# A change to a kernel

A Trainium2 kernel in Tile for eight cores. Each change is traced through the code before it is run; then its result is given, and at the end why.

## The inputs

From the reference program:

~~~python
kernel_name = 'mk_sandwich_d1_jaxref_r8_c62636'
~~~

The reference program's inputs, by name, type and shape, before any split over the cores:

~~~text
L0_attn_x: bfloat16 [16, 512, 128]
L0_attn_W_q: bfloat16 [128, 128]
L0_attn_b_q: bfloat16 [128]
L0_attn_W_k: bfloat16 [128, 128]
L0_attn_b_k: bfloat16 [128]
L0_attn_W_v: bfloat16 [128, 128]
L0_attn_b_v: bfloat16 [128]
L0_attn_W_o: bfloat16 [128, 128]
L0_attn_b_o: bfloat16 [128]
L0_attn_rel_k_table: bfloat16 [5, 8]
L0_attn_rel_v_table: bfloat16 [5, 8]
L0_ffn_router_w: bfloat16 [8, 128]
L0_ffn_router_bias: bfloat16 [8]
L0_ffn_sw1: bfloat16 [128, 256]
L0_ffn_sw3: bfloat16 [128, 256]
L0_ffn_sw2: bfloat16 [256, 128]
L0_ffn_ew1: bfloat16 [8, 128, 128]
L0_ffn_ew2: bfloat16 [8, 128, 128]
~~~

## The kernel

This version passes the check below. Parts that the changes do not touch are left out, as marked.

~~~python
import concourse.bass as bass
from concourse import mybir
FP32 = mybir.dt.float32
BF = mybir.dt.bfloat16
AF = mybir.ActivationFunctionType
ALU = mybir.AluOpType
AX = mybir.AxisListType
H = 16
NE = 8
SCALE = 8.0 ** -0.5
EPS = 1e-5
LIMIT = 70.0
def input_shard_spec():
    return {"L0_attn_x": (("core_a", "core_b", "hbm"), None, None)}
def kernel(tc, ins, outs):
    nc = tc.nc
    out = outs[0]
    g = {k.replace("L0_attn_", "").replace("L0_ffn_", ""): v for k, v in ins.items()}
    from contextlib import ExitStack
    with ExitStack() as st:
        cpool = st.enter_context(tc.sbuf_pool(name="const", bufs=1))
        wk = st.enter_context(tc.sbuf_pool(name="work", bufs=3))
        ppool = st.enter_context(tc.sbuf_pool(name="probs", bufs=12))
        big = st.enter_context(tc.psum_pool(name="big", bufs=4))
        accp = st.enter_context(tc.psum_pool(name="accp", bufs=1))
        misc = st.enter_context(tc.psum_pool(name="misc", bufs=1))
        dpool = st.enter_context(tc.tile_pool(name="dram", bufs=1, space=bass.MemoryType.DRAM))
        def C(shape, dt, name):
            return cpool.tile(shape, dt, name=name)
# ... lines 30 to 38 left out
        def load_x(lo, n):
            t = lo % 4
            nc.sync.dma_start(out=xt[:, lo // 4, 128 * t:128 * (t + n)].rearrange("p (t d) -> p t d", d=128),
                              in_=xv[:, lo // 4, t:t + n, :])
        def xtile(b, t):
            return xt[:, b, 128 * t:128 * t + 128]
# ... lines 45 to 75 left out
        def bias_columns():
            ps_c = misc.tile([128, 32], FP32, name="ps_c", tag="p0")
            nc.tensor.matmul(ps_c[:, 16:26], lhsT=tabx[:].rearrange("p h d -> p (h d)"),
                             rhs=ident[0:10, 0:10], start=True, stop=True)
            nc.tensor.matmul(ps_c[:, 8:11], lhsT=rowb[:], rhs=ident[0:3, 0:3], start=True, stop=True)
            nc.vector.tensor_copy(out=cols[:, 16:26], in_=ps_c[:, 16:26])
            nc.vector.tensor_copy(out=cols[:, 8:11], in_=ps_c[:, 8:11])
            nc.vector.tensor_scalar(out=kb3[:], in0=cols[:, 16:19], scalar1=cols[:, 9:10], scalar2=None, op0=ALU.add)
        def router_columns():
            ps_r = misc.tile([128, NE], FP32, name="ps_r", tag="p0")
            nc.tensor.matmul(ps_r[:], lhsT=rowr[:], rhs=ident[0:NE, 0:NE], start=True, stop=True)
            nc.vector.tensor_copy(out=cols[:, 0:8], in_=ps_r[:])
        rwT, vb3, kd = cols[:, 0:8], C([128, 3], FP32, "vb3"), C([128, 3], FP32, "kd")
        vb = C([128, H, 8], FP32, "vb")
        def late_constants():
            nc.gpsimd.tensor_tensor(out=vb[:], in0=bv_rep[:].rearrange("p (h d) -> p h d", d=8),
                                    in1=rv0_rep[:].unsqueeze(1).to_broadcast([128, H, 8]), op=ALU.add)
# ... lines 93 to 95 left out
        ew1 = C([128, NE, 128], BF, "ew1")
# ... lines 97 to 104 left out
        sel = C([128, NE, 128], BF, "sel")
# ... lines 106 to 111 left out
        def early_constants():
            nc.gpsimd.memset(ones[:], 1.0)
            nc.gpsimd.tensor_copy(out=identf[:], in_=ident[:])
            nc.gpsimd.tensor_copy(out=bones[:], in_=hm[:].unsqueeze(2).to_broadcast([128, H, 8]))
            nc.gpsimd.memset(pnum[:], 0.0)
            nc.gpsimd.affine_select(out=pnum[:, :, 0:8], in_=pnum[:, :, 0:8], pattern=[[-8, H], [-1, 8]],
                                    compare_op=ALU.not_equal, fill=1.0, base=0, channel_multiplier=1)
            nc.gpsimd.memset(pden[:], 0.0)
            nc.gpsimd.tensor_scalar(out=pden[:, :, 8], in0=hm[:], scalar1=0.125, scalar2=0.0, op0=ALU.mult, op1=ALU.add)
        def sel_constant():
            for e in range(NE):
                nc.gpsimd.tensor_copy(out=sel[:, e, :], in_=ident[:, e:e + 1].to_broadcast([128, 128]))
        def later_constants():
            nc.sync.dma_start(out=w["W_o"][:], in_=g["W_o"][:, :])
            nc.sync.dma_start(out=bo_rep[:], in_=g["b_o"][:].partition_broadcast(128))
            xp = g["x"][:, :, :].rearrange("b (u p i) d -> b u p i d", u=2, p=128, i=2)
            for j in range(4):
                nc.sync.dma_start(out=xt2[:, j, :, :], in_=xp[j // 2, j % 2])
            nc.sync.dma_start(out=rb_rep[:], in_=g["router_bias"][:].partition_broadcast(128))
            nc.sync.dma_start(out=sw1[:], in_=g["sw1"][:, :])
            nc.sync.dma_start(out=sw3[:], in_=g["sw3"][:, :])
            nc.sync.dma_start(out=sw2[:], in_=g["sw2"][:, :].rearrange("(c p) d -> p c d", p=128))
            nc.sync.dma_start(out=ew1[:], in_=g["ew1"][:, :, :].rearrange("e p h -> p e h"))
            nc.sync.dma_start(out=ew2[:], in_=g["ew2"][:, :, :].rearrange("e p h -> p e h"))
        def rel_columns():
            nc.vector.tensor_scalar(out=vb3[:], in0=cols[:, 21:24], scalar1=cols[:, 10:11], scalar2=None, op0=ALU.add)
            nc.vector.tensor_scalar(out=kd[:], in0=cols[:, 16:19], scalar1=cols[:, 16:17], scalar2=None,
                                    op0=ALU.subtract)
        def last_constants():
            nc.gpsimd.tensor_scalar(out=bos[:], in0=bo_rep[:], scalar1=1.0 / 128, scalar2=0.0, op0=ALU.mult, op1=ALU.add)
            nc.gpsimd.tensor_scalar(out=rb2[:], in0=rb_rep[:], scalar1=2.0, scalar2=0.0, op0=ALU.mult, op1=ALU.add)
            nc.gpsimd.tensor_scalar(out=sw2h[:], in0=sw2[:], scalar1=0.5, scalar2=0.0, op0=ALU.mult, op1=ALU.add)
        def rstd_of(mv, n, name):
            r = wk.tile([128, n], FP32, name=name + "_r")
            nc.vector.tensor_scalar(out=mv[:, :, 1], in0=mv[:, :, 1], scalar1=EPS, scalar2=None, op0=ALU.add)
            nc.gpsimd.tensor_tensor(out=r[:], in0=mv[:, :, 1], in1=neghalf[:, 0:n], op=ALU.pow)
            return r
        def ln_stats(srcs, name):
            n = len(srcs)
            stt = wk.tile([128, n, 6], FP32, name=name + "_st")
            mv = wk.tile([128, n, 2], FP32, name=name + "_mv")
            for i, s in enumerate(srcs):
                nc.vector.bn_stats(out=stt[:, i, :], in_=s)
            for i in range(n):
                nc.vector.bn_aggr(out=mv[:, i, :], in_=stt[:, i, :])
            return mv, rstd_of(mv, n, name)
        xnT = C([128, 2, 512], BF, "xnT")
        QT = C([128, 2, 512], BF, "QT")
        K0 = C([128, 2, 512], BF, "K0")
        kpad = [C([128, H, 512], BF, f"kpad{b}") for b in range(2)]
        numT = C([128, 2, 512], BF, "numT")
        denT = C([128, 2, 512], BF, "denT")
        def head(b, t0, nt):
# ... lines 165 to 167 left out
            xn = wk.tile([128, nt, 128], BF, name="xn")
# ... lines 169 to 173 left out
            pt = misc.tile([128, nt, 128], BF, name="pt", tag="m")
# ... lines 175 to 178 left out
            pk = misc.tile([128, n], FP32, name="pk", tag="p0")
            nc.tensor.matmul(pk[:], lhsT=w["W_k"][:], rhs=xnT[:, b, lo:lo + n], start=True, stop=True)
            pq = misc.tile([128, n], FP32, name="pq", tag="p1")
# ... lines 182 to 190 left out
            pv = misc.tile([128, n], FP32, name="pv", tag="m")
# ... lines 192 to 194 left out
            def values():
                nc.vector.tensor_tensor(out=vaug[:, 4 * b + t0:4 * b + t0 + nt, :, 0:8],
                                        in0=pv[:].rearrange("p (t h d) -> p t h d", t=nt, d=8),
                                        in1=vb[:].unsqueeze(1).to_broadcast([128, nt, H, 8]), op=ALU.add)
# ... lines 199 to 210 left out
        def diag(b, lo, n):
            l1 = max(lo, 1)
            z = l1 - lo
            T = wk.tile([128, 2, n], BF, name="T")
# ... lines 215 to 221 left out
            pc = misc.tile([128, 2, n], FP32, name="pc", tag="m")
# ... lines 223 to 226 left out
            E = wk.tile([128, 2, n], BF, name="E")
# ... lines 228 to 230 left out
            pv = misc.tile([128, 2, n], FP32, name="pvd", tag="m")
            nc.tensor.matmul(pv[:, 0, :], lhsT=w["W_v"][:], rhs=xnT[:, b, lo:lo + n], start=True, stop=True)
            nc.tensor.matmul(pv[:, 1, z:n], lhsT=w["W_v"][:], rhs=xnT[:, b, l1 - 1:lo + n - 1], start=True, stop=True)
            t1 = wk.tile([128, n], BF, name="t1")
# ... lines 235 to 242 left out
            nc.vector.tensor_tensor(out=denT[:, b, lo:lo + n], in0=E[:, 0, :], in1=E[:, 1, :], op=ALU.add)
        units = [(0, 0, 2), (0, 256, 2), (1, 0, 2), (1, 256, 2)]
        def attn_steps(q0, nt, last=False):
            t0 = q0 // 128
            steps = []
            for gp in range(2):
                h8 = range(8 * gp, 8 * gp + 8)
                if nt == 1:
                    steps += [[(h, kb, q0, 128) for h in h8] for kb in range(t0, -1, -1)]
                    continue
                wide = [[(4 * hg + i, kb, q0, 256) for i in range(4)] for hg in (2 * gp, 2 * gp + 1)
                        for kb in range(t0 + 1)]
                tri = [[(h, t0 + 1, q0 + 128, 128) for h in h8]]
                steps += wide + tri
            if nt == 1:
                steps = [s for kb in range(t0 + 1) for s in (steps[kb], steps[t0 + 1 + kb])]
            if last:
                steps.sort(key=lambda s: -s[0][1])
            return [s[i * len(s) // 2:(i + 1) * len(s) // 2] for s in steps for i in range(2)]
        last_mask = [None]
        def scores(b, step):
            wd = step[0][3]
            S = big.tile([128, 512], FP32, name="S", tag="S")
            rel = step[0][2] - 128 * step[0][1]
            per = 512 // wd
            for i, (h, kb, q0, _) in enumerate(step):
                nc.tensor.matmul(S[:, i * wd:(i + 1) * wd], lhsT=kpad[b][:, h, 128 * kb:128 * kb + 128],
                                 rhs=QT[:, b, q0:q0 + wd], start=True, stop=True, skip_group_check=True)
            P = ppool.tile([128, 512], BF, name="P")
            ex = nc.scalar.activation(out=P[:], in_=S[:], func=AF.Exp, scale=SCALE)
            if rel <= 128:
                cut = min(wd, 129) if rel == 0 else 1
                Pb = P[:].rearrange("p (n w) -> p n w", w=wd)[:, :, 0:cut]
                last_mask[0] = nc.gpsimd.affine_select(out=Pb, in_=Pb, pattern=[[0, per], [1, cut]], compare_op=ALU.is_ge,
                                                       fill=0.0, base=rel - 2, channel_multiplier=-1)
            return P, ex
        def weigh(b, u0, step, P, acc, first):
            wd = step[0][3]
            for i, (h, kb, q0, _) in enumerate(step):
                for o in range(0, wd, 128):
                    nc.tensor.matmul(acc[:, (q0 + o - u0) // 128, h, :], lhsT=P[:, i * wd + o:i * wd + o + 128],
                                     rhs=vaug[:, 4 * b + kb, h, :], start=first, stop=False, skip_group_check=True)
                    first = False
        def finish_acc(b, q0, nt, acc):
            for qt in range(nt):
                q = q0 + 128 * qt
                nc.tensor.matmul(acc[:, qt, :, :], lhsT=numT[:, b, q:q + 128], rhs=pnum[:], start=False,
                                 stop=False, skip_group_check=True)
                nc.tensor.matmul(acc[:, qt, :, :], lhsT=denT[:, b, q:q + 128], rhs=pden[:], start=False,
                                 stop=(qt == nt - 1), skip_group_check=True)
            rc = wk.tile([128, nt, H], FP32, name="rc")
            O = wk.tile([128, nt, H, 8], BF, name="O")
            with tc.high_priority():
                nc.vector.reciprocal(out=rc[:], in_=acc[:, :, :, 8])
                nc.vector.tensor_tensor(out=O[:], in0=acc[:, :, :, 0:8],
                                        in1=rc[:].unsqueeze(3).to_broadcast([128, nt, H, 8]), op=ALU.mult)
            return O
        def transposed(src, nt, tag, dt=BF, idt=None):
            pt = misc.tile([128, nt, 128], dt, name="pt2", tag=tag)
            for i in range(nt):
                nc.tensor.transpose(pt[:, i, :], src[:, i, :], (idt or ident)[:])
            return pt
        def ptag(j):
            return "m" if j >= 3 else f"p{j % 2}"
        def silu(j, f):
            n, tag, xhT = 128 * units[j][2], ptag(j), f["xhT"]
            nt = units[j][2]
            gs = cpool.tile([128, 2, n], BF, name=f"gs{j}")
            cc = 2 // nt
            for c in range(0, 2, cc):
                p1 = misc.tile([128, 2, cc, n], FP32, name="p1", tag=tag)
                for k, ws in enumerate((sw1, sw3)):
                    for d in range(cc):
                        nc.tensor.matmul(p1[:, k, d, :], lhsT=ws[:, 128 * (c + d):128 * (c + d) + 128], rhs=xhT[:],
                                         start=True, stop=True)
                th = wk.tile([128, cc, n], BF, name="th")
                nc.scalar.activation(out=th[:], in_=p1[:, 0, :, :], func=AF.Tanh, scale=0.5)
                uu = wk.tile([128, cc, n], BF, name="uu")
                nc.vector.scalar_tensor_tensor(out=uu[:], in0=th[:], scalar=1.0, in1=p1[:, 0, :, :], op0=ALU.add,
                                               op1=ALU.mult)
                nc.vector.tensor_tensor(out=gs[:, c:c + cc, :], in0=uu[:], in1=p1[:, 1, :, :], op=ALU.mult)
            f["gs"] = gs
        def post(j, O, f, xres=None):
            b, q0, nt = units[j]
            n = 128 * nt
            tag = ptag(j)
            if xres is None:
                xres = xt2[:, j, :, :] if nt == 2 else xtile(b, q0 // 128).unsqueeze(1)
            pt = transposed(O[:].rearrange("p a h d -> p a (h d)"), nt, tag)
            OT = wk.tile([128, n], BF, name="OT")
            nc.vector.tensor_copy(out=OT[:], in_=pt[:].rearrange("p a c -> p (a c)"))
            yield
            pa = misc.tile([128, nt, 128], FP32, name="pa", tag=tag)
            for i in range(nt):
                nc.tensor.matmul(pa[:, i, :], lhsT=OT[:, i::nt], rhs=w["W_o"][:], start=True, stop=False)
                nc.tensor.matmul(pa[:, i, :], lhsT=ones[:], rhs=bos[:], start=False, stop=True)
            mv, r = ln_stats([pa[:, i, :] for i in range(nt)], "lna")
            yield
            x1 = cpool.tile([128, nt, 128], FP32, name=f"x1_{j}")
            for i in range(nt):
                nc.vector.scalar_tensor_tensor(out=x1[:, i, :], in0=pa[:, i, :], scalar=r[:, i:i + 1],
                                               in1=xres[:, i, :], op0=ALU.mult, op1=ALU.add)
            mr = cpool.tile([128, nt], FP32, name=f"mr_{j}")
            for i in range(nt):
                nc.vector.scalar_tensor_tensor(out=mr[:, i:i + 1], in0=mv[:, i, 0:1], scalar=-1.0, in1=r[:, i:i + 1],
                                               op0=ALU.mult, op1=ALU.mult)
            mv2, r2 = ln_stats([x1[:, i, :] for i in range(nt)], "lnb")
            yield
            xf = wk.tile([128, nt, 128], FP32, name="xf")
            for i in range(nt):
                nc.vector.tensor_scalar(out=xf[:, i, :], in0=x1[:, i, :], scalar1=mv2[:, i, 0:1],
                                        scalar2=r2[:, i:i + 1], op0=ALU.subtract, op1=ALU.mult)
            pt = transposed(xf, nt, tag, FP32, identf)
            xfT = wk.tile([128, n], FP32, name="xfT")
            (nc.vector.tensor_copy if j < 3 else nc.scalar.copy)(out=xfT[:], in_=pt[:].rearrange("p a c -> p (a c)"))
            xhT = cpool.tile([128, n], BF, name=f"xhT{j}")
            nc.vector.tensor_copy(out=xhT[:], in_=xfT[:] if j < 3 else pt[:].rearrange("p a c -> p (a c)"))
            yield
            pl = misc.tile([128, nt, NE], FP32, name="pl", tag=tag)
            for i in range(nt):
                nc.tensor.matmul(pl[:, i, :], lhsT=xfT[:, 128 * i:128 * i + 128], rhs=rwT[:], start=True, stop=True)
            t = wk.tile([128, nt, NE], FP32, name="t")
            nc.scalar.activation(out=t[:], in_=pl[:], func=AF.Tanh, scale=0.5)
            ss = wk.tile([128, nt, NE], FP32, name="ss")
            nc.vector.tensor_tensor(out=ss[:], in0=t[:], in1=rb2[:].unsqueeze(1).to_broadcast([128, nt, NE]), op=ALU.add)
            s = wk.tile([128, nt, NE], FP32, name="s")
            nc.vector.tensor_scalar(out=s[:], in0=t[:], scalar1=0.5, scalar2=0.5, op0=ALU.mult, op1=ALU.add)
            m8 = wk.tile([128, nt, 8], FP32, name="m8")
            for i in range(nt):
                nc.vector.max(out=m8[:, i, :], in_=ss[:, i, :])
            den = wk.tile([128, nt], FP32, name="den")
            sm = wk.tile([128, nt, NE], FP32, name="sm")
            for i in range(nt):
                nc.vector.scalar_tensor_tensor(out=sm[:, i, :], in0=ss[:, i, :], scalar=m8[:, i, 1:2], in1=s[:, i, :],
                                               op0=ALU.is_ge, op1=ALU.mult, accum_out=den[:, i:i + 1])
            yield
            alt = wk.tile([128, nt, 2], FP32, name="alt")
            for c, v in enumerate((0.5, 1e30)):
                nc.vector.tensor_scalar(out=alt[:, :, c], in0=den[:], scalar1=1e-9, scalar2=v, op0=ALU.is_le,
                                        op1=ALU.mult)
            de = wk.tile([128, nt], FP32, name="de")
# ... lines 384 to 386 left out
            ma = wk.tile([128, nt, NE], FP32, name="ma")
            cb = comb[j]
            for i in range(nt):
                nc.vector.tensor_scalar(out=ma[:, i, :], in0=ss[:, i, :], scalar1=m8[:, i, 1:2],
                                        scalar2=alt[:, i, 0:1], op0=ALU.is_ge, op1=ALU.mult)
            for i in range(nt):
                nc.vector.scalar_tensor_tensor(out=cb[:, i, 0:NE], in0=sm[:, i, :], scalar=de[:, i:i + 1],
                                               in1=ma[:, i, :], op0=ALU.mult, op1=ALU.add)
            yield
            cT = cpool.tile([128, n], BF, name=f"cT{j}")
            nc.vector.tensor_copy(out=cT[:], in_=transposed(cb, nt, tag)[:].rearrange("p a c -> p (a c)"))
            crep = None
            if j < 3:
                scr = dpool.tile([NE, n], BF, name=f"scr{j}")
                nc.sync.dma_start(out=scr[:], in_=cT[0:NE, :])
                crep = cpool.tile([128, NE, n], BF, name=f"crep{j}")
                nc.sync.dma_start(out=crep[:], in_=scr[:].partition_broadcast(128))
            f.update(x1=x1, mr=mr, xhT=xhT, cT=cT, crep=crep)
            if j < 3:
                yield
                silu(j, f)
        def ffn(j, f, res):
            b, q0, nt = units[j]
            n = 128 * nt
            x1, mr, xhT, cT, crep = [f[k] for k in ("x1", "mr", "xhT", "cT", "crep")]
            tag = ptag(j)
            G = wk.tile([128, NE, n], BF, name="G")
            if "gs" not in f:
                silu(j, f)
                yield
            ne = 512 // n
            for e0 in range(0, NE, ne):
                es = slice(e0, e0 + ne)
                pe = big.tile([128, ne, n], FP32, name="pe", tag="S")
                for e in range(ne):
                    nc.tensor.matmul(pe[:, e, :], lhsT=ew1[:, e0 + e, :], rhs=xhT[:], start=True, stop=True)
                hh = wk.tile([128, ne, n], BF, name="hh")
                nc.scalar.activation(out=hh[:], in_=pe[:], func=AF.Gelu)
                if crep is None:
                    pcb = misc.tile([128, ne, n], FP32, name="pcb", tag=f"p{(e0 // ne) % 2}")
                    for e in range(ne):
                        nc.tensor.matmul(pcb[:, e, :], lhsT=sel[:, e0 + e, :], rhs=cT[:], start=True, stop=True)
                    cbb = pcb
                    if e0 + ne <= NE // 2:
                        cbb = wk.tile([128, ne, n], BF, name="cbb")
                        nc.scalar.copy(out=cbb[:], in_=pcb[:])
                    nc.vector.tensor_tensor(out=G[:, es, :], in0=hh[:], in1=cbb[:], op=ALU.mult)
                else:
                    nc.vector.tensor_tensor(out=G[:, es, :], in0=hh[:], in1=crep[:, es, :], op=ALU.mult)
                if e0 + ne == NE // 2 or e0 + ne == NE:
                    yield
            gs = f["gs"]
            if j < 2:
                py = accp.tile([128, nt, 128], FP32, name="py", tag="acc")
            else:
                py = misc.tile([128, nt, 128], FP32, name="pyl", tag=tag)
            for i in range(nt):
                for c in range(2):
                    nc.tensor.matmul(py[:, i, :], lhsT=gs[:, c, 128 * i:128 * i + 128], rhs=sw2h[:, c, :],
                                     start=(c == 0), stop=False)
                for e in range(NE):
                    nc.tensor.matmul(py[:, i, :], lhsT=G[:, e, 128 * i:128 * i + 128], rhs=ew2[:, e, :],
                                     start=False, stop=(e == NE - 1))
            with tc.high_priority():
                mv, r = ln_stats([py[:, i, :] for i in range(nt)], "lnc")
            yield
            with tc.high_priority():
                k = wk.tile([128, nt], FP32, name="k")
                for i in range(nt):
                    nc.vector.scalar_tensor_tensor(out=k[:, i:i + 1], in0=mv[:, i, 0:1], scalar=r[:, i:i + 1],
                                                   in1=mr[:, i:i + 1], op0=ALU.mult, op1=ALU.subtract, reverse1=True)
                yy = wk.tile([128, nt, 128], FP32, name="yy")
                for i in range(nt):
                    nc.scalar.activation(out=yy[:, i, :], in_=py[:, i, :], func=AF.Identity, scale=r[:, i:i + 1],
                                         bias=k[:, i:i + 1])
                nc.gpsimd.tensor_tensor(out=res[:], in0=yy[:], in1=x1[:], op=ALU.add)
        bnd = C([128, 4], FP32, "bnd")
        prod = C([128, 1], BF, "prod")
        okmin = C([128, 1], BF, "okmin")
        unsafe = C([1, 1], mybir.dt.int32, "unsafe")
        def amax(o, i):
            nc.vector.tensor_reduce(out=o, in_=i, axis=AX.X, op=ALU.max, apply_absolute_value=True)
        def score_bound():
            nc.gpsimd.memset(xt[:, :, 512:516], 0.0)
            mx = C([128, 8], FP32, "mx")
            for i, src in enumerate((QT, K0)):
                for b in range(2):
                    amax(mx[:, 2 * i + b:2 * i + b + 1], src[:, b, :])
                    yield
                nc.vector.tensor_tensor(out=bnd[:, i:i + 1], in0=mx[:, 2 * i:2 * i + 1],
                                        in1=mx[:, 2 * i + 1:2 * i + 2], op=ALU.max)
            amax(bnd[:, 2:3], kd[:, 1:3])
            nc.vector.scalar_tensor_tensor(out=prod[:], in0=bnd[:, 1:2], scalar=bnd[:, 2:3], in1=bnd[:, 0:1],
                                           op0=ALU.add, op1=ALU.mult)
            yield
            pb = misc.tile([128, 1], FP32, name="pb", tag="m")
            nc.tensor.matmul(pb[:], lhsT=bones[:].rearrange("p h d -> p (h d)"), rhs=prod[:], start=True, stop=True)
            nc.vector.tensor_scalar(out=xt[:, 0, 512:513], in0=pb[:], scalar1=SCALE, scalar2=LIMIT, op0=ALU.mult,
                                    op1=ALU.is_le)
            yield
        def gather_inputs(cc):
            cc.remote_dma_broadcast_einops(xall[:], xt[:].rearrange("p b c -> p (b c)"), remote_sem=cc.sems[4],
                                           repeat="R p f -> S p R f")
            yield
        def judge(cc):
            cc.wait_inc(cc.sems[4], 16, acquire=[xall[:]])
            nc.vector.tensor_reduce(out=okmin[:], in_=xall[:, :, 512], axis=AX.X, op=ALU.min)
            pn = misc.tile([1, 1], FP32, name="pn", tag="m")
            nc.tensor.matmul(pn[:], lhsT=okmin[:], rhs=ones[:, 0:1], start=True, stop=True)
            nc.vector.tensor_scalar(out=unsafe[:], in0=pn[:], scalar1=127.5, scalar2=None, op0=ALU.is_lt)
        def true_max_path(sp):
            units.append((0, 0, 1))
            xr = xall[:].rearrange("p r c -> p (r c)")
            band = sp.tile([128, 3, 4, 512], BF, name="band")
            nc.gpsimd.memset(band[:], 0.0)
            for k, (op, fill) in enumerate(((ALU.not_equal, 1.0), (ALU.not_equal, 1.0), (ALU.is_ge, -1e30))):
                nc.gpsimd.affine_select(out=band[:, k], in_=band[:, k], pattern=[[128, 4], [-1, 512]], compare_op=op,
                                        fill=fill, base=-1 if k == 1 else 0, channel_multiplier=1)
            rv = sp.tile([128, 5, 8], BF, name="rv")
            nc.sync.dma_start(out=rv[:], in_=g["rel_v_table"][:, :].partition_broadcast(128))
            dv = sp.tile([128, 2, 8], FP32, name="dv")
            nc.vector.tensor_tensor(out=dv[:], in0=rv[:, 1:3, :], in1=rv[:, 0:1, :].to_broadcast([128, 2, 8]),
                                    op=ALU.subtract)
            kd2 = sp.tile([128, 2], BF, name="kd2")
            nc.vector.tensor_copy(out=kd2[:], in_=kd[:, 1:3])
            with tc.For_i(0, 16) as ib:
                xc = sp.tile([128, 4, 128], BF, name="xc")
                nc.vector.tensor_copy(out=xc[:].rearrange("p t d -> p (t d)"), in_=xr[:, bass.ds(ib * 516, 512)])
                mv, r = ln_stats([xc[:, i, :] for i in range(4)], "ln1")
                xn = sp.tile([128, 4, 128], BF, name="sxn")
                for i in range(4):
                    nc.vector.tensor_scalar(out=xn[:, i, :], in0=xc[:, i, :], scalar1=mv[:, i, 0:1],
                                            scalar2=r[:, i:i + 1], op0=ALU.subtract, op1=ALU.mult)
                xT = sp.tile([128, 512], BF, name="sxT")
                nc.vector.tensor_copy(out=xT[:], in_=transposed(xn, 4, "m")[:].rearrange("p a c -> p (a c)"))
                qk = sp.tile([128, 2, 512], BF, name="qk")
                for i, (wn, bias) in enumerate((("W_q", cols[:, 8:9]), ("W_k", kb3[:, 0:1]))):
                    pq = misc.tile([128, 512], FP32, name="spq", tag="p0")
                    nc.tensor.matmul(pq[:], lhsT=w[wn][:], rhs=xT[:], start=True, stop=True)
                    nc.vector.tensor_scalar(out=qk[:, i, :], in0=pq[:], scalar1=bias, scalar2=None, op0=ALU.add)
                pv = misc.tile([128, 4, 128], FP32, name="spv", tag="m")
                for i in range(4):
                    nc.tensor.matmul(pv[:, i, :], lhsT=xT[:, 128 * i:128 * i + 128], rhs=w["W_v"][:], start=True,
                                     stop=True)
                va = sp.tile([128, 4, 128], BF, name="va")
                nc.vector.tensor_tensor(out=va[:], in0=pv[:], in1=vb[:].rearrange("p h d -> p (h d)").unsqueeze(1)
                                        .to_broadcast([128, 4, 128]), op=ALU.add)
                yout = sp.tile([128, 4, 128], BF, name="yout")
                for qt in range(4):
                    O = sp.tile([128, 1, H, 8], BF, name="sO")
                    for h in range(H):
                        qm = wk.tile([128, 128], BF, name="qm")
                        nc.vector.tensor_scalar(out=qm[:], in0=qk[:, 0, 128 * qt:128 * qt + 128],
                                                scalar1=hm[:, h:h + 1], scalar2=None, op0=ALU.mult)
                        S = big.tile([128, 512], FP32, name="sS", tag="S")
                        nc.tensor.matmul(S[:], lhsT=qm[:], rhs=qk[:, 1, :], start=True, stop=True)
                        pc = misc.tile([128, 2], FP32, name="spc", tag="m")
                        nc.tensor.matmul(pc[:], lhsT=qm[:], rhs=kd2[:], start=True, stop=True)
                        s1 = sp.tile([128, 512], FP32, name="s1")
                        c2 = wk.tile([128, 2], FP32, name="c2")
                        nc.vector.tensor_copy(out=c2[:], in_=pc[:])
                        nc.vector.scalar_tensor_tensor(out=s1[:], in0=band[:, 0, qt, :], scalar=c2[:, 1:2], in1=S[:],
                                                       op0=ALU.mult, op1=ALU.add)
                        nc.vector.scalar_tensor_tensor(out=s1[:], in0=band[:, 1, qt, :], scalar=c2[:, 0:1],
                                                       in1=s1[:], op0=ALU.mult, op1=ALU.add)
                        nc.vector.tensor_tensor(out=s1[:], in0=s1[:], in1=band[:, 2, qt, :], op=ALU.add)
                        m = wk.tile([128, 1], FP32, name="smax")
                        nc.vector.tensor_reduce(out=m[:], in_=s1[:], axis=AX.X, op=ALU.max)
                        nc.vector.tensor_scalar(out=m[:], in0=m[:], scalar1=-SCALE, scalar2=None, op0=ALU.mult)
                        P = sp.tile([128, 4, 128], BF, name="sP")
                        den = wk.tile([128, 1], FP32, name="sden")
                        nc.scalar.activation(out=P[:].rearrange("p a c -> p (a c)"), in_=s1[:], func=AF.Exp,
                                             scale=SCALE, bias=m[:], accum_out=den[:])
                        pe = wk.tile([128, 2], FP32, name="spe")
                        for i in range(2):
                            nc.vector.scalar_tensor_tensor(out=s1[:], in0=P[:].rearrange("p a c -> p (a c)"),
                                                           scalar=1.0, in1=band[:, 1 - i, qt, :], op0=ALU.mult,
                                                           op1=ALU.mult, accum_out=pe[:, i:i + 1])
                        PT = sp.tile([128, 4, 128], BF, name="sPT")
                        nc.vector.tensor_copy(out=PT[:], in_=transposed(P, 4, "p0")[:])
                        pa = accp.tile([128, 8], FP32, name="spa", tag="acc")
                        for kb in range(4):
                            nc.tensor.matmul(pa[:], lhsT=PT[:, kb, :], rhs=va[:, kb, 8 * h:8 * h + 8],
                                             start=(kb == 0), stop=(kb == 3))
                        o1 = wk.tile([128, 8], FP32, name="so1")
                        nc.vector.scalar_tensor_tensor(out=o1[:], in0=dv[:, 0, :], scalar=pe[:, 0:1], in1=pa[:],
                                                       op0=ALU.mult, op1=ALU.add)
                        nc.vector.scalar_tensor_tensor(out=o1[:], in0=dv[:, 1, :], scalar=pe[:, 1:2], in1=o1[:],
# ... lines 575 to 583 left out
        res = [C([128, nt, 128], BF, f"res{j}") for j, (b, q0, nt) in enumerate(units)]
# ... lines 585 to 587 left out
        def zero_kpad1():
            for h in range(H):
                (nc.vector if h < 6 or 8 <= h < 11 else nc.gpsimd).memset(kpad[1][:, h, :], 0.0)
                yield
        def chain(*gens):
            for gen in gens:
                yield from gen
        def urgent(gen, offset=None):
            while True:
                with tc.high_priority(offset):
                    if next(gen, done) is done:
                        return
                yield
        def call(fn):
            fn()
            yield
        def advance(live):
            for e in list(live):
                if next(e[0], done) is done:
                    live.remove(e)
        heads = [head(0, 0, 2), head(0, 2, 2), head(1, 0, 4)]
        nc.gpsimd.memset(dmy[:], 0.0)
        nc.scalar.activation(out=dmy[:], in_=dmy[:], func=AF.Exp)
        zeros = zero_kpad1()
        with tc.manual_schedule(engines={mybir.EngineType.DVE}):
            for _ in range(8):
                next(zeros)
            next(heads[0])
            for _ in range(3):
                next(zeros)
            nc.gpsimd.memset(vaug[:, :, :, 8:9], 1.0)
            for _ in zeros:
                pass
            late_constants()
            next(heads[0])
            bias_columns()
            for _ in range(2):
                next(heads[0])
            next(heads[1])
            for _ in heads[0]:
                pass
            next(heads[1])
            next(heads[1])
        early_constants()
        def zero_combs():
            nc.gpsimd.memset(combs[:], 0.0)
        plan = [(j, s, i == 0, i == len(st) - 1) for j, (b, q0, nt) in enumerate(units)
                for st in [attn_steps(q0, nt, j == 3)] for i, s in enumerate(st)]
        begins = [next(k for k, p in enumerate(plan) if p[0] == j) for j in range(4)]
        def paced(gen):
            while True:
                with tc.issue_after(last_mask[0].ins):
                    if next(gen, done) is done:
                        return
                yield
        extra = [(0, call(later_constants)), (0, urgent(heads[1])),
                 (8, chain(call(rel_columns), diag(0, 0, 256))), (10, heads[2]), (13, call(router_columns)),
                 (11, paced(call(last_constants))), (13, paced(call(zero_combs))), (28, paced(call(sel_constant))),
                 (begins[1] + 10, diag(0, 256, 256)), (begins[2] - 8, diag(1, 0, 256)),
                 (begins[3] - 4, diag(1, 256, 256))]
        LAG = 4
        live, held, acc = [], {}, None
        def share(cc, j):
            cc.remote_dma_broadcast_einops(every[j][:], res[j][:].rearrange("p a d -> p (a d)"),
                                           remote_sem=cc.sems[j], repeat="R p f -> S p R f")
            cc.wait_inc(cc.sems[j], 16, acquire=[every[j][:]])
            yield
        with tc.collective(replica_groups=[list(range(8))], shared_outs=[e[:] for e in every + [xall]],
                           sems=5) as cc:
            for k in range(len(plan) + LAG):
                if k < len(plan):
                    j, step, _, _ = plan[k]
                    held[k] = scores(units[j][0], step)
                if k == len(plan) - 1:
                    le = held[k][1]
                    with tc.issue_after(le.ins):
                        nc.scalar.activation(out=dmy[:], in_=dmy[:], func=AF.Gelu)
                if k >= LAG:
                    j, step, first, last = plan[k - LAG]
                    b, q0, nt = units[j]
                    if first:
                        acc = accp.tile([128, nt, H, 9], FP32, name="acc", tag="acc")
                    weigh(b, q0, step, held.pop(k - LAG)[0], acc, first)
                    if last:
                        live.append((post(j, finish_acc(b, q0, nt, acc), f[j]), 2))
                live += [(gen, 1) for at, gen in extra if at == k]
                if k == 44:
                    live.append((chain(score_bound(), gather_inputs(cc)), 1))
                for e in list(live):
                    if (k % 2 or e[1] == 2) and next(e[0], done) is done:
                        live.remove(e)
            judge(cc)
            with tc.issue_after(le.ins):
                last = [urgent(gen) for gen, _ in live[-1:]]
                live[-1] = (last[0], 1)
                rest = chain(*[chain(ffn(j, f[j], res[j]), share(cc, j)) for j in range(3)])
                while live:
                    advance(live)
                    next(rest, None)
                    next(rest, None)
                live = [(rest, 1), (chain(urgent(ffn(3, f[3], res[3])), share(cc, 3)), 1)]
                while live:
                    advance(live)
        oA = out[:, :, :].rearrange("(r b) (u p i) d -> b u p r (i d)", r=8, u=2, p=128, i=2)
        for j in range(4):
            nc.sync.dma_start(out=oA[j // 2, j % 2], in_=every[j][:])
        flag = nc.values_load(unsafe[:], min_val=0, max_val=1)
        with tc.If(flag != 0):
            with tc.sbuf_pool(name="slow", bufs=1) as sp:
                true_max_path(sp)
~~~

## The check

Each version is built for the chip and then run in the instruction-level simulator with its race detector on. The run must end, and the outputs must be finite and agree with the reference within bounds. A version can fail by a data race, a semaphore race, a deadlock, NaN or inf, wrong values, a read of memory that it has not written, or a refusal by the build. The simulator fills memory that was never written with NaN and refuses most reads of bytes that still belong to an earlier tile. Tile gives a tile its slot at its first write; tiles of one tag take their slots in the order in which the code first writes them, while other ready work may be reordered; a deadlock over slots is found when the kernel is built. The race detector takes semaphore waits and drains, with what follows from them, as order. Queue order serves between TensorE's matmuls and transposes, except in the row-tile case below; on another engine it does not order a compute instruction's write after an earlier compute instruction's read, whatever the distance. It also counts as data races, when nothing orders them, two engines on one PSUM bank and 32-partition quadrant, reads included; two matmuls from different row tiles of one tiling mode into one bank and quadrant; and two Pool instructions in which different Q7 cores both read or both write the same 16 partitions, the cores being counted from each operand's start partition. A wait on an engine's compute instruction covers its earlier compute instructions. Most reads of SBUF or PSUM bytes last written under another tensor's name are refused, padding included.

## Change 1, to the kernel above

~~~diff
--- before.py
+++ after.py
@@ -305,9 +305,10 @@
         def ptag(j):
             return "m" if j >= 3 else f"p{j % 2}"
         def silu(j, f):
-            n, tag, xhT = 128 * units[j][2], ptag(j), f["xhT"]
+            n, tag, xhT = 128 * units[j][2], ("p1" if j == 3 else ptag(j)), f["xhT"]
             nt = units[j][2]
             gs = cpool.tile([128, 2, n], BF, name=f"gs{j}")
+            f["gs"] = gs
             cc = 2 // nt
             for c in range(0, 2, cc):
                 p1 = misc.tile([128, 2, cc, n], FP32, name="p1", tag=tag)
@@ -317,11 +318,12 @@
                                          start=True, stop=True)
                 th = wk.tile([128, cc, n], BF, name="th")
                 nc.scalar.activation(out=th[:], in_=p1[:, 0, :, :], func=AF.Tanh, scale=0.5)
+                yield
                 uu = wk.tile([128, cc, n], BF, name="uu")
                 nc.vector.scalar_tensor_tensor(out=uu[:], in0=th[:], scalar=1.0, in1=p1[:, 0, :, :], op0=ALU.add,
                                                op1=ALU.mult)
                 nc.vector.tensor_tensor(out=gs[:, c:c + cc, :], in0=uu[:], in1=p1[:, 1, :, :], op=ALU.mult)
-            f["gs"] = gs
+                yield
         def post(j, O, f, xres=None):
             b, q0, nt = units[j]
             n = 128 * nt
@@ -329,13 +331,14 @@
             if xres is None:
                 xres = xt2[:, j, :, :] if nt == 2 else xtile(b, q0 // 128).unsqueeze(1)
             pt = transposed(O[:].rearrange("p a h d -> p a (h d)"), nt, tag)
+            yield
             OT = wk.tile([128, n], BF, name="OT")
             nc.vector.tensor_copy(out=OT[:], in_=pt[:].rearrange("p a c -> p (a c)"))
-            yield
             pa = misc.tile([128, nt, 128], FP32, name="pa", tag=tag)
             for i in range(nt):
                 nc.tensor.matmul(pa[:, i, :], lhsT=OT[:, i::nt], rhs=w["W_o"][:], start=True, stop=False)
                 nc.tensor.matmul(pa[:, i, :], lhsT=ones[:], rhs=bos[:], start=False, stop=True)
+            yield
             mv, r = ln_stats([pa[:, i, :] for i in range(nt)], "lna")
             yield
             x1 = cpool.tile([128, nt, 128], FP32, name=f"x1_{j}")
@@ -353,16 +356,18 @@
                 nc.vector.tensor_scalar(out=xf[:, i, :], in0=x1[:, i, :], scalar1=mv2[:, i, 0:1],
                                         scalar2=r2[:, i:i + 1], op0=ALU.subtract, op1=ALU.mult)
             pt = transposed(xf, nt, tag, FP32, identf)
+            yield
             xfT = wk.tile([128, n], FP32, name="xfT")
             (nc.vector.tensor_copy if j < 3 else nc.scalar.copy)(out=xfT[:], in_=pt[:].rearrange("p a c -> p (a c)"))
             xhT = cpool.tile([128, n], BF, name=f"xhT{j}")
             nc.vector.tensor_copy(out=xhT[:], in_=xfT[:] if j < 3 else pt[:].rearrange("p a c -> p (a c)"))
-            yield
+            f.update(xhT=xhT, x1=x1, mr=mr)
             pl = misc.tile([128, nt, NE], FP32, name="pl", tag=tag)
             for i in range(nt):
                 nc.tensor.matmul(pl[:, i, :], lhsT=xfT[:, 128 * i:128 * i + 128], rhs=rwT[:], start=True, stop=True)
             t = wk.tile([128, nt, NE], FP32, name="t")
             nc.scalar.activation(out=t[:], in_=pl[:], func=AF.Tanh, scale=0.5)
+            yield
             ss = wk.tile([128, nt, NE], FP32, name="ss")
             nc.vector.tensor_tensor(out=ss[:], in0=t[:], in1=rb2[:].unsqueeze(1).to_broadcast([128, nt, NE]), op=ALU.add)
             s = wk.tile([128, nt, NE], FP32, name="s")
@@ -392,54 +397,61 @@
             for i in range(nt):
                 nc.vector.scalar_tensor_tensor(out=cb[:, i, 0:NE], in0=sm[:, i, :], scalar=de[:, i:i + 1],
                                                in1=ma[:, i, :], op0=ALU.mult, op1=ALU.add)
+            pt = transposed(cb, nt, tag)
             yield
             cT = cpool.tile([128, n], BF, name=f"cT{j}")
-            nc.vector.tensor_copy(out=cT[:], in_=transposed(cb, nt, tag)[:].rearrange("p a c -> p (a c)"))
+            nc.vector.tensor_copy(out=cT[:], in_=pt[:].rearrange("p a c -> p (a c)"))
             crep = None
             if j < 3:
                 scr = dpool.tile([NE, n], BF, name=f"scr{j}")
                 nc.sync.dma_start(out=scr[:], in_=cT[0:NE, :])
                 crep = cpool.tile([128, NE, n], BF, name=f"crep{j}")
                 nc.sync.dma_start(out=crep[:], in_=scr[:].partition_broadcast(128))
-            f.update(x1=x1, mr=mr, xhT=xhT, cT=cT, crep=crep)
+            f.update(cT=cT, crep=crep)
             if j < 3:
                 yield
-                silu(j, f)
-        def ffn(j, f, res):
-            b, q0, nt = units[j]
-            n = 128 * nt
-            x1, mr, xhT, cT, crep = [f[k] for k in ("x1", "mr", "xhT", "cT", "crep")]
-            tag = ptag(j)
-            G = wk.tile([128, NE, n], BF, name="G")
-            if "gs" not in f:
-                silu(j, f)
-                yield
-            ne = 512 // n
-            for e0 in range(0, NE, ne):
-                es = slice(e0, e0 + ne)
+                yield from silu(j, f)
+        def experts(j, f):
+            nt = units[j][2]
+            n, ne = 128 * nt, 4 // nt
+            f["G"] = cpool.tile([128, NE, n], BF, name=f"G{j}") if j == 3 else wk.tile([128, NE, n], BF, name="G")
+            f["hh"] = []
+            for p in range(NE // ne):
                 pe = big.tile([128, ne, n], FP32, name="pe", tag="S")
                 for e in range(ne):
-                    nc.tensor.matmul(pe[:, e, :], lhsT=ew1[:, e0 + e, :], rhs=xhT[:], start=True, stop=True)
-                hh = wk.tile([128, ne, n], BF, name="hh")
+                    nc.tensor.matmul(pe[:, e, :], lhsT=ew1[:, ne * p + e, :], rhs=f["xhT"][:], start=True, stop=True)
+                hh = (cpool.tile([128, ne, n], BF, name=f"hh{j}_{p}") if j == 3 else
+                      wk.tile([128, ne, n], BF, name="hh"))
                 nc.scalar.activation(out=hh[:], in_=pe[:], func=AF.Gelu)
-                if crep is None:
-                    pcb = misc.tile([128, ne, n], FP32, name="pcb", tag=f"p{(e0 // ne) % 2}")
-                    for e in range(ne):
-                        nc.tensor.matmul(pcb[:, e, :], lhsT=sel[:, e0 + e, :], rhs=cT[:], start=True, stop=True)
-                    cbb = pcb
-                    if e0 + ne <= NE // 2:
-                        cbb = wk.tile([128, ne, n], BF, name="cbb")
-                        nc.scalar.copy(out=cbb[:], in_=pcb[:])
-                    nc.vector.tensor_tensor(out=G[:, es, :], in0=hh[:], in1=cbb[:], op=ALU.mult)
-                else:
-                    nc.vector.tensor_tensor(out=G[:, es, :], in0=hh[:], in1=crep[:, es, :], op=ALU.mult)
-                if e0 + ne == NE // 2 or e0 + ne == NE:
-                    yield
-            gs = f["gs"]
+                f["hh"].append(hh)
+                yield
+        def gate(j, f, p):
+            nt = units[j][2]
+            n, ne = 128 * nt, 4 // nt
+            es = slice(ne * p, ne * p + ne)
+            if f["crep"] is None:
+                src = f["cbb"][p]
+            else:
+                src = f["crep"][:, es, :]
+            nc.vector.tensor_tensor(out=f["G"][:, es, :], in0=f["hh"][p][:], in1=src, op=ALU.mult)
+        def spread_gates(j, f, p):
+            nt = units[j][2]
+            n, ne = 128 * nt, 4 // nt
+            pcb = misc.tile([128, ne, n], FP32, name="pcb", tag=f"p{p % 2}")
+            for e in range(ne):
+                nc.tensor.matmul(pcb[:, e, :], lhsT=sel[:, ne * p + e, :], rhs=f["cT"][:], start=True, stop=True)
+            if p < 2:
+                cbb = wk.tile([128, ne, n], BF, name="cbb")
+                nc.scalar.copy(out=cbb[:], in_=pcb[:])
+                pcb = cbb
+            f.setdefault("cbb", []).append(pcb[:])
+        def finish(j, f, res):
+            nt = units[j][2]
+            x1, mr, gs, G = [f[k] for k in ("x1", "mr", "gs", "G")]
             if j < 2:
                 py = accp.tile([128, nt, 128], FP32, name="py", tag="acc")
             else:
-                py = misc.tile([128, nt, 128], FP32, name="pyl", tag=tag)
+                py = misc.tile([128, nt, 128], FP32, name="pyl", tag=ptag(j))
             for i in range(nt):
                 for c in range(2):
                     nc.tensor.matmul(py[:, i, :], lhsT=gs[:, c, 128 * i:128 * i + 128], rhs=sw2h[:, c, :],
@@ -447,19 +459,28 @@
                 for e in range(NE):
                     nc.tensor.matmul(py[:, i, :], lhsT=G[:, e, 128 * i:128 * i + 128], rhs=ew2[:, e, :],
                                      start=False, stop=(e == NE - 1))
-            with tc.high_priority():
-                mv, r = ln_stats([py[:, i, :] for i in range(nt)], "lnc")
-            yield
-            with tc.high_priority():
-                k = wk.tile([128, nt], FP32, name="k")
-                for i in range(nt):
-                    nc.vector.scalar_tensor_tensor(out=k[:, i:i + 1], in0=mv[:, i, 0:1], scalar=r[:, i:i + 1],
-                                                   in1=mr[:, i:i + 1], op0=ALU.mult, op1=ALU.subtract, reverse1=True)
-                yy = wk.tile([128, nt, 128], FP32, name="yy")
-                for i in range(nt):
-                    nc.scalar.activation(out=yy[:, i, :], in_=py[:, i, :], func=AF.Identity, scale=r[:, i:i + 1],
-                                         bias=k[:, i:i + 1])
-                nc.gpsimd.tensor_tensor(out=res[:], in0=yy[:], in1=x1[:], op=ALU.add)
+            yield
+            mv, r = ln_stats([py[:, i, :] for i in range(nt)], "lnc")
+            yield
+            k = wk.tile([128, nt], FP32, name="k")
+            for i in range(nt):
+                nc.vector.scalar_tensor_tensor(out=k[:, i:i + 1], in0=mv[:, i, 0:1], scalar=r[:, i:i + 1],
+                                               in1=mr[:, i:i + 1], op0=ALU.mult, op1=ALU.subtract, reverse1=True)
+            yy = wk.tile([128, nt, 128], FP32, name="yy")
+            for i in range(nt):
+                nc.scalar.activation(out=yy[:, i, :], in_=py[:, i, :], func=AF.Identity, scale=r[:, i:i + 1],
+                                     bias=k[:, i:i + 1])
+            nc.gpsimd.tensor_tensor(out=res[:], in0=yy[:], in1=x1[:], op=ALU.add)
+        def ffn(j, f, res):
+            ne = 4 // units[j][2]
+            if "gs" not in f:
+                yield from silu(j, f)
+            for p, _ in enumerate(experts(j, f)):
+                yield
+                if f["crep"] is None:
+                    spread_gates(j, f, p)
+                gate(j, f, p)
+            yield from finish(j, f, res)
         bnd = C([128, 4], FP32, "bnd")
         prod = C([128, 1], BF, "prod")
         okmin = C([128, 1], BF, "okmin")
@@ -497,8 +518,8 @@
         def true_max_path(sp):
             units.append((0, 0, 1))
             xr = xall[:].rearrange("p r c -> p (r c)")
-            band = sp.tile([128, 3, 4, 512], BF, name="band")
-            nc.gpsimd.memset(band[:], 0.0)
+            band = kpad[0][:, 0:12, :].rearrange("p (k t) c -> p k t c", k=3)
+            nc.gpsimd.memset(kpad[0][:, 0:12, :], 0.0)
             for k, (op, fill) in enumerate(((ALU.not_equal, 1.0), (ALU.not_equal, 1.0), (ALU.is_ge, -1e30))):
                 nc.gpsimd.affine_select(out=band[:, k], in_=band[:, k], pattern=[[128, 4], [-1, 512]], compare_op=op,
                                         fill=fill, base=-1 if k == 1 else 0, channel_multiplier=1)
@@ -677,17 +698,44 @@
                     if (k % 2 or e[1] == 2) and next(e[0], done) is done:
                         live.remove(e)
             judge(cc)
-            with tc.issue_after(le.ins):
-                last = [urgent(gen) for gen, _ in live[-1:]]
-                live[-1] = (last[0], 1)
-                rest = chain(*[chain(ffn(j, f[j], res[j]), share(cc, j)) for j in range(3)])
-                while live:
-                    advance(live)
-                    next(rest, None)
-                    next(rest, None)
-                live = [(rest, 1), (chain(urgent(ffn(3, f[3], res[3])), share(cc, 3)), 1)]
-                while live:
-                    advance(live)
+            ET = mybir.EngineType
+            with tc.issue_after(le.ins), tc.manual_schedule(engines={ET.PE, ET.DVE, ET.Pool, ET.Activation}):
+                first, lp = live[:-1], live[-1][0]
+                rest = chain(*[gen for gen, _ in first], *[chain(ffn(j, f[j], res[j]), share(cc, j)) for j in range(3)])
+                def others(n):
+                    for _ in range(n):
+                        next(rest, None)
+                fl = f[3]
+                others(2)
+                for n in (3, 3, 3, 2, 2):
+                    next(lp)
+                    others(n)
+                ex, sl = experts(3, fl), silu(3, fl)
+                next(sl)
+                next(ex)
+                next(ex)
+                others(1)
+                next(lp)
+                next(ex)
+                next(ex)
+                next(sl)
+                next(lp)
+                next(sl)
+                others(2)
+                next(lp, None)
+                for p in range(4):
+                    spread_gates(3, fl, p)
+                    if p == 1:
+                        next(sl)
+                        others(1)
+                    gate(3, fl, p)
+                others(2)
+                for _ in finish(3, fl, res[3]):
+                    others(4)
+                for _ in rest:
+                    pass
+                for _ in share(cc, 3):
+                    pass
         oA = out[:, :, :].rearrange("(r b) (u p i) d -> b u p r (i d)", r=8, u=2, p=128, i=2)
         for j in range(4):
             nc.sync.dma_start(out=oA[j // 2, j % 2], in_=every[j][:])
~~~

### Trace

1. Hunks in order.
- `silu`: tag becomes "p1" for j=3, `f["gs"]` is set early, two yields per trip of c.
- `post`: yields move. `pt` (tag "m" for j=3) now crosses a yield before `OT` reads it; the same holds for the `xf` and `cb` transposes. `f.update` is split.
- `ffn` is split into `experts` (tag "S", with `G3` and `hh3_p` in cpool for j=3), `gate`, `spread_gates` (tags p0/p1), `finish` (acc, or `ptag(j)`).
- `band` becomes a view of `kpad[0]`.
- The tail becomes a hand-written order under `tc.manual_schedule` for PE, DVE, Pool and Activation.

2. Sizes. Units 0 to 3 each have nt=2, so n=256, ne=2, cc=1. `p1`, `pe` and `pcb` are 2x256 fp32 = 2 KiB, one bank each. PSUM holds 4 (S) + 1 (acc) + 3 (p0, p1, m) = 8 banks, and misc has bufs=1. So each of p0, p1 and m has exactly one slot. In SBUF, `G3` (4 KiB) and four `hh3_p` (1 KiB each) add 8 KiB; `band` gave up 3x4x512x2 = 12 KiB. Growth is small against that, and the total cannot be formed.

3. `band`: `kpad[0][:, 0:12, :]` with k=3 gives t=4 and c=512, the old shape. The memset of `kpad[0][:, 0:12, :]` writes all of it under the name kpad0 before `affine_select` reads it. Closed for the printed lines; part of `true_max_path` is left out.

4. New names. `f["xhT"]`, `x1` and `mr` are set at `f.update(xhT=xhT, x1=x1, mr=mr)` before `experts(3, fl)` first runs. `cT` and `crep` are set at the last `next(lp, None)`, before `spread_gates(3, fl, 0)`. `G` and `hh` are set by `experts`, before `gate`. All are written before they are read.

5. What is in `live` when the tail begins? `attn_steps` for q0=0 gives (2+1)x2 = 6 steps, halved into 12; for q0=256 it gives (6+1)x2 = 14, halved into 28. The plan has 12+28+12+28 = 80 entries, begins = 0, 12, 40, 52, and the loop ends at k=83. `post(2)` starts at k=55 with 13 yields, so it ends at k=68. The score bound starts at 44 and needs 8 odd trips, ending at 59. `diag(1, 256, 256)` starts at 48 and has 18 odd trips from 49 to 83; its left-out lines hide its yields, but its last printed line writes `denT`, which `finish_acc` at k=83 reads, and about thirty lines do not hold 18 yields. `post(3)` is appended at k=83 and advanced once. Hence `first` is empty and `lp` is `post(3)` stopped after its first transposes.

6. Steps of `rest`, seven per unit: s1 pe0/hh0; s2 gate0, pe1/hh1; s3 and s4 likewise; s5 gate3 and the `py` matmuls; s6 `ln_stats`; s7 `k`, `yy`, `res` and the share. Unit 0 is steps 1 to 7, unit 1 steps 8 to 14, unit 2 steps 15 to 21.

7. Judge: `pn` has tag "m" and is traced while `pt` of `post(3)` still holds "m" until the `OT` copy inside the manual block. Is that a cycle? It is if the block's DVE work must follow `judge`'s last `tensor_scalar`. `judge` stands outside the block, and the printed lines do not show whether the block is tied to what precedes it. This stays open as a risk.

8. The tail up to the gates. `others(2)` reaches step 2; the loop `(3, 3, 3, 2, 2)` reaches 15; `others(1)` reaches 16. Tag "m": `pa`, the `xf` transposes, `pl` and the `cb` transposes are each read by `post(3)` itself before its next tile; no step of `rest` takes "m". Tag "acc": `py` of unit 0 (step 5) is released by `yy` at step 7, before step 12. Tag "S" has four slots, each freed by its own Gelu. These close.

9. Silu of unit 3. c=0 writes `p1`, and `uu` and `gs` read it at the second `next(sl)`. c=1 writes `p1` at the third, with its reads left to the fourth, inside p==1. `others(2)` reaches step 18; then cT.

10. The loop over p, p=0: `pcb` takes p0 and the Activation copy into `cbb` frees it; gate 0 runs. p=1: `pcb` takes p1, still held by silu's c=1 tile. Does that block? PE waits for `uu` and `gs`, which DVE executes next after gate 0, and these need only the tanh and the p1 tile. No cycle.

11. Still p=1: `others(1)` is step 19, which is s5 of unit 2. `finish(2)` takes `misc.tile(... name="pyl", tag=ptag(j))`, and ptag(2) is "p0". So `py` of unit 2 takes p0 after `pcb` of p=0 and stops at its first yield, unread. Then gate 1.

12. p=2: `spread_gates` writes a new `pcb` with tag `p{2 % 2}` = p0. Its first matmul needs p0 released by `py` of unit 2, whose readers are `bn_stats` in step 20 and `yy` in step 21. Both are traced by `others(2)` after the whole p loop.

13. Could DVE reach step 20 first? For p=2 no copy is made (`if p < 2`), so `f["cbb"][2]` is the PSUM tile, and gate 2 on DVE reads `pcb` itself. DVE's order in the manual block is gate 1, gate 2, gate 3, then `ln_stats` of unit 2. Gate 2 waits for the p=2 matmul, the matmul waits for p0, p0 waits for `bn_stats` of unit 2, and `bn_stats` stands behind gate 2 on DVE. The ring closes. With free scheduling DVE could run `bn_stats` ahead of gate 2; `manual_schedule` naming DVE takes that freedom away. VectorE's queue is strict FIFO, as the Trainium skill says (PSUM — Partial Sum Buffer), so nothing overtakes at run time either.

14. Could an off-by-one save it? If `rest` were one step behind, step 19 would fall after the p loop and p0 would be free. Step 5 shows `first` empty, and the sum 2+13+1+2+1 = 19 is fixed, so the `py` matmuls do come between the p=0 and p=2 tiles.

15. Remaining places. p=3 takes p1, freed by the copy of p=1. `finish(3)` takes "m", freed by the cT copy. Neither adds a fault.

16. Weighing. The p0 cycle between gate 2 and the statistics of unit 2 follows from the printed order with one slot, on every run of the scheduler that keeps DVE in code order; the "m" tile across `judge` is a second possible cycle of the same kind. Both would be found while slots are assigned, before any value exists. The forecast is a deadlock, found at build.

Verdict before the run: it deadlocks (chance of passing: 9 in 100).

### Result

The version deadlocked.

~~~text
concourse.bass_interp.DeadlockException: Deadlock detected!
Tile pcb_1937 (needed by I-1938, InstMatmult from kernel.py::442) is waiting for a slot of tag 'p0' of pool 'misc' (bufs=1); all of that tag's slots are held by pyl_1915.
If the tiles on a line above must be live at the same time, raise bufs= for their tag or give some of them another tag.
Core 0, ins I-1939, InstMatmult from kernel.py::442 deadlocked waiting for instruction I-1938, InstMatmult from kernel.py::442 to start in instruction I-1939
Core 0, ins I-1940, InstTensorTensor from kernel.py::436 deadlocked waiting for instruction I-1938, InstMatmult from kernel.py::442 to complete in instruction I-1940
Core 0, ins I-1940, InstTensorTensor from kernel.py::436 deadlocked waiting for instruction I-1939, InstMatmult from kernel.py::442 to complete in instruction I-1940
Core 0, ins I-1942, InstMatmult from kernel.py::442 deadlocked waiting for instruction I-1939, InstMatmult from kernel.py::442 to start in instruction I-1942
Core 0, ins I-1944, InstTensorTensor from kernel.py::436 deadlocked waiting for instruction I-1940, InstTensorTensor from kernel.py::436 to start in instruction I-1944
Core 0, ins I-1947, InstBNStats from kernel.py::154 deadlocked waiting for instruction I-1944, InstTensorTensor from kernel.py::436 to start in instruction I-1947
Core 0, ins I-1948, InstBNStats from kernel.py::154 deadlocked waiting for instru
~~~

## Trying a fix

Steps 11 to 13 found it: pyl_1915 is unit 2's `py` on p0, pcb_1937 the p=2 gate tile, I-1940 gate 2, I-1947 the statistics. The message is cut. `py` needs another slot; "acc" is idle there and keeps the hand-written order.

~~~diff
--- before.py
+++ after.py
@@ -449,5 +449,5 @@
             nt = units[j][2]
             x1, mr, gs, G = [f[k] for k in ("x1", "mr", "gs", "G")]
-            if j < 2:
+            if j < 3:
                 py = accp.tile([128, nt, 128], FP32, name="py", tag="acc")
             else:
~~~

Unit 2's `py` at step 19 waits only for `yy` of unit 1, traced at step 14, so p0 passes from the p=0 tile, freed by its copy, to the p=2 tile. PSUM stays at eight banks, and `py` fits the "acc" bank. No other ring shows in the printed order. The remaining risk is a race that the deadlock hid, and it weighs modestly. Chance of passing: 85 in 100.

The patched version passed the check.

The run confirms that unit 2's `py` on "acc" ends the deadlock and that no further fault shows; it does not test a chip, on which the patched version was not run. The patch cures the fault. Unit 2's `py` now shares a slot with unit 1's, but the printed order did not let the two overlap: PE reaches unit 2's `py` only after the gate tile of p=1, which waits for silu's second tanh, and Activation keeps that tanh behind `yy` of unit 1. Moving `others(1)` behind the p loop is another place for a fix, not tried here.

## Why change 1 failed

The rule that decides the case: where an engine keeps code order, the last reader of a tile in a one-slot tag must not stand behind work that needs the next tile of that tag. The one slot comes from `bufs=1` of `misc`, the fixed order from `manual_schedule`, which names DVE.

The kernel before the change also put unit 3's gate tiles and unit 2's `py` on p0. There no `manual_schedule` covered the tail, and the code wrote unit 2's `py` and its readers ahead of every gate tile of unit 3.

On a chip. The build stops while the instructions are being ordered, so no program exists and nothing reaches a chip.

The trace in hindsight. The forecast was right, by the reported cause. Steps 11 to 13 decided it and hold.

The length of `diag` in step 5 rested on left-out lines, as did the emptiness of `first`; the report that unit 2's `py` held p0 when the p=2 tile asked for it bears the count out. Step 7's doubt, `pn` on "m" across `judge`, is answered by the patched version: it keeps those lines and builds. Step 10's hand-over of p1 is likewise no cycle, since the patched version keeps it too.

To carry over. When a manual engine order interleaves two generators that share a one-slot tag, list that tag's tiles in code order and check that no reader of a tile stands, directly or through other engines, behind work that waits for the next one. A reader traced after the next tile's first write is harmless if nothing ahead of it needs that tile, as with silu's c=1 tile on p1.
